# Ordering of the wrapped halo-row transfers against the convolutions in the four-slot ring, from the start-up prologue through the last phase

A Trainium2 kernel in raw Bass, reviewed for correctness before it was run.

## The reference

~~~python
import numpy as np
import jax
import jax.numpy as jnp
def _softmax(x, axis=-1):
    return jax.nn.softmax(x, axis=axis)
def _gelu(x):
    return jax.nn.gelu(x, approximate=True)
def _silu(x):
    return jax.nn.silu(x)
def _sigmoid(x):
    return jax.nn.sigmoid(x)
def _layernorm(x, axis=-1, eps=1e-5):
    m = jnp.mean(x, axis=axis, keepdims=True)
    v = jnp.var(x, axis=axis, keepdims=True)
    return (x - m) / jnp.sqrt(v + eps)
def _scatter_add(tgt, idx, src, axis=0):
    return tgt.at[idx].add(src)
def _segment_sum(src, seg, n):
    return jax.ops.segment_sum(src, seg, n)
kernel_name = 'mk_conv_preact_d4_conv_nchw16_536d5a'
def setup_inputs(seed: int = 0):
    np.random.seed(seed)
    _w = jnp.asarray
    def _rec_inputs():
        import jax
        import jax.numpy as jnp
        _gk = jax.random.key(seed)
        x = -9.26e-05 + 0.9999 * jax.random.normal(jax.random.fold_in(_gk, 1), (16, 16, 384, 384), jnp.float32)
        return x
    x = _rec_inputs()
    def _L0_conv_setup():
        import jax, jax.numpy as jnp
        import numpy as np
        B, CIN, COUT, K, H, W_SP = (16, 16, 16, 3, 384, 384)
        key = jax.random.key(seed)
        k1, k2 = jax.random.split(key)
        x = jax.random.normal(k1, (B, CIN, H, W_SP), dtype=jnp.float32)
        W = jax.random.normal(k2, (COUT, CIN, K, K), dtype=jnp.float32) * 0.05
        return {'x': x, 'W': W}
    _L0_conv_all = _L0_conv_setup()
    _L0_conv_in = {k: v for k, v in _L0_conv_all.items() if k in ('W', )}
    del _L0_conv_all
    def _L1_conv_setup():
        import jax, jax.numpy as jnp
        import numpy as np
        B, CIN, COUT, K, H, W_SP = (16, 16, 16, 3, 384, 384)
        key = jax.random.key(seed)
        k1, k2 = jax.random.split(key)
        x = jax.random.normal(k1, (B, CIN, H, W_SP), dtype=jnp.float32)
        W = jax.random.normal(k2, (COUT, CIN, K, K), dtype=jnp.float32) * 0.05
        return {'x': x, 'W': W}
    _L1_conv_all = _L1_conv_setup()
    _L1_conv_in = {k: v for k, v in _L1_conv_all.items() if k in ('W', )}
    del _L1_conv_all
    def _L2_conv_setup():
        import jax, jax.numpy as jnp
        import numpy as np
        B, CIN, COUT, K, H, W_SP = (16, 16, 16, 3, 384, 384)
        key = jax.random.key(seed)
        k1, k2 = jax.random.split(key)
        x = jax.random.normal(k1, (B, CIN, H, W_SP), dtype=jnp.float32)
        W = jax.random.normal(k2, (COUT, CIN, K, K), dtype=jnp.float32) * 0.05
        return {'x': x, 'W': W}
    _L2_conv_all = _L2_conv_setup()
    _L2_conv_in = {k: v for k, v in _L2_conv_all.items() if k in ('W', )}
    del _L2_conv_all
    def _L3_conv_setup():
        import jax, jax.numpy as jnp
        import numpy as np
        B, CIN, COUT, K, H, W_SP = (16, 16, 16, 3, 384, 384)
        key = jax.random.key(seed)
        k1, k2 = jax.random.split(key)
        x = jax.random.normal(k1, (B, CIN, H, W_SP), dtype=jnp.float32)
        W = jax.random.normal(k2, (COUT, CIN, K, K), dtype=jnp.float32) * 0.05
        return {'x': x, 'W': W}
    _L3_conv_all = _L3_conv_setup()
    _L3_conv_in = {k: v for k, v in _L3_conv_all.items() if k in ('W', )}
    del _L3_conv_all
    return {
        "x": x,
        "L0_conv_W": _L0_conv_in["W"],
        "L1_conv_W": _L1_conv_in["W"],
        "L2_conv_W": _L2_conv_in["W"],
        "L3_conv_W": _L3_conv_in["W"],
    }
def reference(x, L0_conv_W, L1_conv_W, L2_conv_W, L3_conv_W):
    import jax
    import jax.numpy as jnp
    def _L0_conv_ref(x, W):
        import jax, jax.numpy as jnp
        import numpy as np
        B, CIN, COUT, K, H, W_SP = (16, 16, 16, 3, 384, 384)
        b, cin, h, w = x.shape
        cout, _, kh, kw = W.shape
        mask = (x >= 0).astype(x.dtype)
        att = mask.reshape(b, cin, kh, h // kh, kw, w // kw).mean(axis=(3, 5))
        att = att.reshape(b, cin, kh * kw)
        att = kh * kw * jax.nn.softmax(att, axis=2) - 1.0
        att = 1.0 + jax.nn.sigmoid(att).reshape(b, cin, kh, kw)
        wmod = W[None, :, :, :, :] * att[:, None, :, :, :]
        def conv_one(xi, wi):
            return jax.lax.conv_general_dilated(xi[None], wi, window_strides=(1, 1), padding=[(1, 1), (1, 1)], dimension_numbers=('NCHW', 'OIHW', 'NCHW'))[0]
        y = jax.vmap(conv_one)(x, wmod)
        return y
    def _L1_conv_ref(x, W):
        import jax, jax.numpy as jnp
        import numpy as np
        B, CIN, COUT, K, H, W_SP = (16, 16, 16, 3, 384, 384)
        b, cin, h, w = x.shape
        cout, _, kh, kw = W.shape
        mask = (x >= 0).astype(x.dtype)
        att = mask.reshape(b, cin, kh, h // kh, kw, w // kw).mean(axis=(3, 5))
        att = att.reshape(b, cin, kh * kw)
        att = kh * kw * jax.nn.softmax(att, axis=2) - 1.0
        att = 1.0 + jax.nn.sigmoid(att).reshape(b, cin, kh, kw)
        wmod = W[None, :, :, :, :] * att[:, None, :, :, :]
        def conv_one(xi, wi):
            return jax.lax.conv_general_dilated(xi[None], wi, window_strides=(1, 1), padding=[(1, 1), (1, 1)], dimension_numbers=('NCHW', 'OIHW', 'NCHW'))[0]
        y = jax.vmap(conv_one)(x, wmod)
        return y
    def _L2_conv_ref(x, W):
        import jax, jax.numpy as jnp
        import numpy as np
        B, CIN, COUT, K, H, W_SP = (16, 16, 16, 3, 384, 384)
        b, cin, h, w = x.shape
        cout, _, kh, kw = W.shape
        mask = (x >= 0).astype(x.dtype)
        att = mask.reshape(b, cin, kh, h // kh, kw, w // kw).mean(axis=(3, 5))
        att = att.reshape(b, cin, kh * kw)
        att = kh * kw * jax.nn.softmax(att, axis=2) - 1.0
        att = 1.0 + jax.nn.sigmoid(att).reshape(b, cin, kh, kw)
        wmod = W[None, :, :, :, :] * att[:, None, :, :, :]
        def conv_one(xi, wi):
            return jax.lax.conv_general_dilated(xi[None], wi, window_strides=(1, 1), padding=[(1, 1), (1, 1)], dimension_numbers=('NCHW', 'OIHW', 'NCHW'))[0]
        y = jax.vmap(conv_one)(x, wmod)
        return y
    def _L3_conv_ref(x, W):
        import jax, jax.numpy as jnp
        import numpy as np
        B, CIN, COUT, K, H, W_SP = (16, 16, 16, 3, 384, 384)
        b, cin, h, w = x.shape
        cout, _, kh, kw = W.shape
        mask = (x >= 0).astype(x.dtype)
        att = mask.reshape(b, cin, kh, h // kh, kw, w // kw).mean(axis=(3, 5))
        att = att.reshape(b, cin, kh * kw)
        att = kh * kw * jax.nn.softmax(att, axis=2) - 1.0
        att = 1.0 + jax.nn.sigmoid(att).reshape(b, cin, kh, kw)
        wmod = W[None, :, :, :, :] * att[:, None, :, :, :]
        def conv_one(xi, wi):
            return jax.lax.conv_general_dilated(xi[None], wi, window_strides=(1, 1), padding=[(1, 1), (1, 1)], dimension_numbers=('NCHW', 'OIHW', 'NCHW'))[0]
        y = jax.vmap(conv_one)(x, wmod)
        return y
    def _gn(v, G=8, eps=1e-5):
        B_, C_, H_, W_ = v.shape
        g = v.reshape(B_, G, C_ // G, H_, W_)
        m = jnp.mean(g, axis=(2, 3, 4), keepdims=True)
        s = jnp.var(g, axis=(2, 3, 4), keepdims=True)
        return ((g - m) / jnp.sqrt(s + eps)).reshape(v.shape)
    def _ln_c(v, eps=1e-6):
        m = jnp.mean(v, axis=1, keepdims=True)
        s = jnp.var(v, axis=1, keepdims=True)
        return (v - m) / jnp.sqrt(s + eps)
    def _ln_t(v, eps=1e-5):
        m = jnp.mean(v, axis=-1, keepdims=True)
        s = jnp.var(v, axis=-1, keepdims=True)
        return (v - m) / jnp.sqrt(s + eps)
    def _to_tokens(v):
        B_, C_, H_, W_ = v.shape
        return v.reshape(B_, C_, H_ * W_).transpose(0, 2, 1)
    def _from_tokens(t, like):
        B_, C_, H_, W_ = like.shape
        return t.transpose(0, 2, 1).reshape(B_, C_, H_, W_)
    x = x + _L0_conv_ref(_gn(x), L0_conv_W)
    x = x + _L1_conv_ref(_gn(x), L1_conv_W)
    x = x + _L2_conv_ref(_gn(x), L2_conv_W)
    x = x + _L3_conv_ref(_gn(x), L3_conv_W)
    return x
_drawn_inputs = setup_inputs
def setup_inputs(seed=0):
    import zlib
    import numpy as np
    out = dict(_drawn_inputs(seed))
    spreads = {}
    factors = {}
    for name, (base, spread) in spreads.items():
        noise = np.random.default_rng([zlib.crc32(name.encode()), seed]).standard_normal(out[name].shape)
        drawn = base * np.exp(spread * noise) if base else spread * noise
        out[name] = jnp.asarray(drawn.astype(out[name].dtype))
    for name, factor in factors.items():
        out[name] = (out[name] * factor).astype(out[name].dtype)
    return out
~~~

## The kernel before

This version failed with a data race:

~~~text
RaceCondition: Single-core race (core 0)
WRITE(halo) without proper synchronization with prior op READ(halo) which is PE instruction #40, but this WRITE is only synchronized with PE instructions through #3. The current op is SDMA packets on HWDGE queue of SP (qSPDynamicHW) engines 0,1,2,3,4,5,6,7,8,9,10,11,12,13,14,15 (#321 on engine 0).
Prior Instruction I-11185 :  PE Matmult out=[dt.float32@ps_set:[[4096, 32], [1, 384]]] in=[dt.float16@halo_set:[[6176, 96], [1, 384]], dt.float16@wborder0_set:[[96, 96], [1, 32]]] start_tensor_calc=False stop_tensor_calc=False tile_size=(128, 32) tile_position=(0, 0) 
Current Instruction I-394 :  SP DMACopy out=[dt.float16@halo_set:[[6176, 32], [1, 1], [1, 386]]] in=[dt.float16@split_set+1203934:[[24704, 16], [6176, 2], [1, 386]]] queue=qSPDynamicHW mode=Copy oob_is_err=True cce_op=AluOpType.bypass single_packet=False ant_dge_precooked=False  update:S[halo_done3]+=16
~~~

~~~python
from contextlib import ExitStack
import concourse.bass as bass
from concourse import mybir
F32 = mybir.dt.float32
F16 = mybir.dt.float16
BF16 = mybir.dt.bfloat16
U8 = mybir.dt.uint8
ALU = mybir.AluOpType
ACT = mybir.ActivationFunctionType
AX = mybir.AxisListType
P = 128
B, C, H, W = 16, 16, 384, 384
L = 4
KK = 3
BR = P // C
NB = H // BR
TY = 4
NC = NB // TY
CH = TY * W
RING = 4
WP = W + 2
HS = BR * C * KK
GROUP = 2
GN = GROUP * H * W
AN = (H // KK) * (W // KK)
NR = KK * KK
EPS = 1e-5
WSCALE = 64.0
SMALL = 384
ROWS = []
for t in range(TY):
    inner = [(1, 2), (3, 4), (5, 6)]
    inner.insert(t, (0, 7))
    ROWS.append([r for pair in inner for r in pair])
NMASK = KK * TY * BR
CONSTS = 2 * P + NMASK + 2
MEAN_INCS = 2
PREP_INCS = 10
SCALE_INCS = 2
SPREAD_INCS = 5
WEIGHT_INCS = 2 * TY + 2
MODULATIONS = TY + 1
HALO_DMAS = 16
CHUNK_DMAS = 16
class Schedule:
    def __init__(self, mean_after, stats_after, counts, variances, splits):
        self.mean_after = mean_after
        self.stats_after = stats_after
        self.counts = counts
        self.variances = variances
        self.splits = splits
RESIDENT = Schedule(
    0, 8,
    {0: [0], 1: [1], 2: [2], 3: [3], 4: [4], 5: [5], 6: [6, 7], 7: [8]},
    {s: [2 * s - 2, 2 * s - 1] for s in range(1, 7)},
    {s: [s + RING] for s in range(NC)},
)
ARRIVING = Schedule(
    2, 9,
    {2: [0], 3: [1], 4: [2], 5: [3], 6: [4, 5], 7: [6, 7], 8: [8]},
    {3: [0, 1], 4: [2, 3], 5: [4, 5], 6: [6, 7], 7: [8, 9], 8: [10, 11]},
    {**{s: [s + RING] for s in range(NC - RING)}, 8: [], 9: [12, 13], 10: [14], 11: [15]},
)
SUM_LAG = 3
def build(nc, x_in, dense_in, border_in, const_in, out):
    with ExitStack() as ctx:
        def sb(name, shape, dt):
            return ctx.enter_context(nc.sbuf_tensor(name, shape, dt))
        def sem(name):
            return ctx.enter_context(nc.semaphore(name))
        img = [sb(f"image{p}", [P, NC * CH], F32) for p in range(2)]
        split = sb("split", [P, 2, RING * TY, WP], F16)
        halo = sb("halo", [96, RING * TY, WP], F16)
        normed = sb("normed", [P, CH], F32)
        wdense = [sb(f"wdense{p}", [P, 2, TY, HS], F16) for p in range(2)]
        wborder = [sb(f"wborder{p}", [96, KK * 2 * C], F16) for p in range(2)]
        dense = sb("dense", [P, TY, HS], F32)
        border = sb("border", [96, KK * 2 * C], F32)
        const = sb("const", [P, CONSTS], F32)
        zeros = sb("zeros", [C, 2 * WP], F16)
        over = sb("over", [P, TY * TY * (W // KK)], U8)
        dump = [sb(f"dump{i}", [P, CH], BF16) for i in range(3)]
        sums = [sb(f"sums{p}", [P, NC], F32) for p in range(2)]
        squares = sb("squares", [P, NC], F32)
        counts = sb("counts", [P, NR], F32)
        mean = sb("mean", [P, 1], F32)
        negmean = sb("negmean", [P, 1], F32)
        stats = sb("stats", [P, NC + NR], F32)
        var = sb("var", [P, 1], F32)
        vareps = sb("vareps", [P, 1], F32)
        scale = [sb(f"scale{p}", [P, 1], F32) for p in range(2)]
        shift = [sb(f"shift{p}", [P, 1], F32) for p in range(2)]
        top = sb("top", [P, 1], F32)
        att = [sb(f"att{i}", [P, NR], F32) for i in range(6)]
        esum = sb("esum", [P, 1], F32)
        erec = sb("erec", [P, 1], F32)
        spread = [sb(f"spread{i}", [P, TY, KK, BR], F32) for i in range(3)]
        ps = ctx.enter_context(nc.psum_tensor("ps", [P, 2, TY, 512], F32))
        group_m = const[:, 0:P]
        channel_m = const[:, P:2 * P]
        mask = const[:, 2 * P:2 * P + NMASK].rearrange("p (k t s) -> p k t s", k=KK, t=TY)
        neghalf = const[:, 2 * P + NMASK:2 * P + NMASK + 1]
        one = const[:, 2 * P + NMASK + 1:2 * P + NMASK + 2]
        const_loaded = sem("const_loaded")
        zeroed = sem("zeroed")
        loaded = [sem(f"loaded{i}") for i in range(4)]
        stored = [sem(f"stored{i}") for i in range(4)]
        fresh_summed = sem("fresh_summed")
        conv_done = sem("conv_done")
        banks_free = sem("banks_free")
        normed_done = sem("normed_done")
        high_done = sem("high_done")
        low_done = sem("low_done")
        halo_done = [sem(f"halo_done{i}") for i in range(RING)]
        mean_psum = sem("mean_psum")
        mean_ready = sem("mean_ready")
        counted = sem("counted")
        squared = sem("squared")
        stats_psum = sem("stats_psum")
        prep = sem("prep")
        scale_ready = sem("scale_ready")
        exps = sem("exps")
        spreaded = sem("spreaded")
        dense_loaded = sem("dense_loaded")
        modulated = sem("modulated")
        weights_ready = sem("weights_ready")
        def chunk(p, c):
            return img[p][:, c * CH:(c + 1) * CH]
        def max_zero(value):
            return max(value, 0) if isinstance(value, int) else value
        def rows4(ap):
            return ap.rearrange("p (b w) -> p b w", w=W)
        def ring_rows(part, slot):
            return split[:, part, slot * TY:(slot + 1) * TY, 1:1 + W]
        block = ctx.enter_context(nc.Block())
        @block.sync
        def _(sp):
            def transfer(p, c, image, store):
                for t in range(TY):
                    for q in reversed(range(BR // 2)):
                        a, b = ROWS[t][2 * q], ROWS[t][2 * q + 1]
                        row = (c * TY + t) * BR
                        tensor = out if store else x_in
                        dram = tensor[bass.ds(image, 1), :, row + a:row + b + 1:b - a, :].rearrange("i c s w -> (i c) s w")
                        sram = img[p][32 * q:32 * q + 32, c * CH + t * W:c * CH + (t + 1) * W]
                        if store:
                            sp.dma_start(dram, sram).then_inc(stored[c % 4], 16)
                        else:
                            sp.dma_start(sram, dram).then_inc(loaded[c % 4], 16)
            def store(p, c, pair, number):
                sp.wait_ge(banks_free, number + 3)
                transfer(p, c, 2 * pair + p, True)
            def load(p, c, pair):
                sp.wait_ge(stored[c % 4], 16 * CHUNK_DMAS * (3 * (2 * pair - 2 + p) + c // 4 + 1))
                transfer(p, c, 2 * pair + p, False)
            def send(c, t, side):
                slot = c % RING
                at = slot * TY + t
                to = (at + 1) % (RING * TY) if side == 0 else (at - 1) % (RING * TY)
                first = 32 * t + (1 if side == 0 else 0)
                both = split[first:first + 2 * C - 1:2, :, at, :]
                high = split[first:first + 2 * C - 1:2, 0, at, :]
                if c == 0 and t == 0 and side == 1:
                    side, to = 0, 0
                    both, high = zeros[:, :].rearrange("c (k w) -> c k w", k=2), zeros[:, 0:WP]
                if c == NC - 1 and t == TY - 1 and side == 0:
                    side, to = 1, at
                    both, high = zeros[:, :].rearrange("c (k w) -> c k w", k=2), zeros[:, 0:WP]
                sp.dma_start(halo[32 * side:32 * side + 32, to, :], both).then_inc(halo_done[slot], 16)
                sp.dma_start(halo[64 + side:64 + side + 2 * C - 1:2, to, :], high).then_inc(halo_done[slot], 16)
            def halo_sends(c, number):
                sp.wait_ge(high_done, number + 1)
                sp.wait_ge(low_done, number + 1)
                for t in range(TY):
                    for side in range(2):
                        if (t, side) != (TY - 1, 0):
                            send(c, t, side)
            def load_weights(layer, k):
                sp.wait_ge(weights_ready, WEIGHT_INCS * (k + 1))
                sp.dma_start(dense[:, :, :], dense_in[bass.ds(layer, 1), :, :].rearrange("l p (t n) -> (l p) t n", t=TY)).then_inc(dense_loaded, 16)
                sp.dma_start(border[:, :], border_in[bass.ds(layer, 1), :, :].rearrange("l p n -> (l p) n")).then_inc(dense_loaded, 16)
            def phase(sch, p, k, pair, layer_after, jobs):
                for i in range(NC):
                    if i == 2:
                        load_weights(layer_after, k)
                    for q in sch.splits[i]:
                        halo_sends(q % NC, 12 * k + q)
                        if q == i + RING:
                            for job, jp, c, which in jobs.get(i, []):
                                if job == "store":
                                    store(jp, c, which, 12 * k + c)
                                else:
                                    load(jp, c, which)
                        sp.wait_ge(conv_done, 12 * k + q - RING + 2)
                        send(q % NC, TY - 1, 0)
                    if i + RING not in sch.splits[i]:
                        for job, jp, c, which in jobs.get(i, []):
                            if job == "store":
                                store(jp, c, which, 12 * k + c)
                            else:
                                load(jp, c, which)
            sp.dma_start(const[:, :], const_in).then_inc(const_loaded, 16)
            sp.dma_start(dense[:, :, :], dense_in[0].rearrange("p (t n) -> p t n", t=TY)).then_inc(dense_loaded, 16)
            sp.dma_start(border[:, :], border_in[0]).then_inc(dense_loaded, 16)
            first = [(p, c) for p in range(2) for c in range(NC)][:-1]
            for n, (p, c) in enumerate(first[:16]):
                if n >= 4:
                    sp.wait_ge(fresh_summed, n - 3)
                transfer(p, c, p, False)
            sp.wait_ge(zeroed, 3)
            for q in range(RING):
                halo_sends(q, q)
                send(q, TY - 1, 0)
            for n, (p, c) in enumerate(first):
                if n >= 16:
                    sp.wait_ge(fresh_summed, n - 3)
                    transfer(p, c, p, False)
            def head(pair, missing):
                jobs = {0: [("load", 1, NC - 1, pair)]}
                if missing:
                    phase(ARRIVING, 0, 8 * pair, pair, 0, jobs)
                phase(RESIDENT, 1, 8 * pair + 1, pair, 1, {})
            def middle(pair):
                with sp.Fori(1, L - 1) as layer:
                    phase(RESIDENT, 0, 8 * pair + 2 * layer, pair, layer, {})
                    phase(RESIDENT, 1, 8 * pair + 2 * layer + 1, pair, layer + 1, {})
            def tail(pair, more):
                even = {i: [("store", 0, i, pair)] + ([("load", 0, i - 1, pair + 1)] if more and i else []) for i in range(NC)}
                odd = {i: [("store", 1, i, pair)] + ([("load", 1, i - 1, pair + 1)] if more and i else []) for i in range(NC)}
                if more:
                    odd[0].append(("load", 0, NC - 1, pair + 1))
                phase(RESIDENT, 0, 8 * pair + 6, pair, L - 1, even)
                phase(ARRIVING, 1, 8 * pair + 7, pair, 0, odd)
            with sp.Fori(0, B // 2 - 1) as pair:
                head(pair, True)
                middle(pair)
                tail(pair, True)
            head(B // 2 - 1, True)
            middle(B // 2 - 1)
            tail(B // 2 - 1, False)
            for i in range(4):
                sp.wait_ge(stored[i], 16 * CHUNK_DMAS * (NC // 4) * B)
        @block.scalar
        def _(act):
            def fresh(p, c, image):
                act.wait_ge(loaded[c % 4], 16 * CHUNK_DMAS * (3 * image + c // 4 + 1))
                act.wait_ge(fresh_summed, NC * image + c)
                nc.scalar.activation(dump[2][:, :], chunk(p, c), ACT.Identity,
                                     accum_out=sums[p][:, c:c + 1]).then_inc(fresh_summed, 1)
            def square(p, c, n):
                act.wait_ge(mean_ready, MEAN_INCS * (n + 1))
                act.wait_ge(squared, max_zero(NC * n + c - 1))
                nc.scalar.activation(dump[c % 2][:, :], chunk(p, c), ACT.Square, bias=negmean[:, :],
                                     accum_out=squares[:, c:c + 1]).then_inc(squared, 1)
            def normalise(p, c, number, free=None):
                if free is not None:
                    act.wait_ge(conv_done, free)
                act.wait_ge(low_done, number)
                nc.scalar.activation(normed[:, :], chunk(p, c), ACT.Identity, bias=shift[p][:, :],
                                     scale=scale[p][:, :]).then_inc(normed_done, 1)
                nc.scalar.activation(ring_rows(0, c % RING), rows4(chunk(p, c)), ACT.Identity, bias=shift[p][:, :],
                                     scale=scale[p][:, :]).then_inc(high_done, 1)
            def exp_shares(n):
                act.wait_ge(prep, PREP_INCS * n + 5)
                nc.scalar.activation(att[1][:, :], att[0][:, :], ACT.Exp, accum_out=esum[:, :]).then_inc(exps, 1)
            def exp_sigmoid(n):
                act.wait_ge(prep, PREP_INCS * n + 7)
                nc.scalar.activation(att[3][:, :], att[2][:, :], ACT.Exp, bias=one, scale=-float(NR)).then_inc(exps, 1)
            def phase(sch, p, k, sums_due):
                n = k + 1
                for i in range(NC):
                    if i == sch.stats_after:
                        exp_shares(n)
                        act.wait_ge(scale_ready, SCALE_INCS * (n + 1))
                    for q in sch.splits[i]:
                        normalise(p if q < NC else 1 - p, q % NC, 12 * k + q, 12 * k + q - RING + 1)
                    if i == sch.stats_after:
                        exp_sigmoid(n)
                    for fp, c, image in sums_due.get(i, []):
                        fresh(fp, c, image)
                    for c in sch.variances.get(i, []):
                        square(1 - p, c, n)
            act.wait_ge(const_loaded, 16)
            for c in range(NC):
                fresh(0, c, 0)
            for c in range(NC):
                square(0, c, 0)
            exp_shares(0)
            act.wait_ge(scale_ready, SCALE_INCS)
            act.wait_ge(zeroed, 3)
            for q in range(RING):
                normalise(0, q, q)
            exp_sigmoid(0)
            for c in range(NC - SUM_LAG):
                fresh(1, c, 1)
            def head(pair):
                phase(ARRIVING, 0, 8 * pair, {0: [(1, NC - 3, 2 * pair + 1)], 1: [(1, NC - 2, 2 * pair + 1), (1, NC - 1, 2 * pair + 1)]})
                phase(RESIDENT, 1, 8 * pair + 1, {})
            def middle(pair):
                with act.Fori(1, L - 1) as layer:
                    phase(RESIDENT, 0, 8 * pair + 2 * layer, {})
                    phase(RESIDENT, 1, 8 * pair + 2 * layer + 1, {})
            def tail(pair, more):
                even, odd = {}, {}
                if more:
                    even = {i: [(0, i - SUM_LAG, 2 * pair + 2)] for i in range(SUM_LAG, NC)}
                    odd = {i: [(1, i - SUM_LAG, 2 * pair + 3)] for i in range(SUM_LAG, NC)}
                    odd[0] = [(0, NC - 3, 2 * pair + 2)]
                    odd[1] = [(0, NC - 2, 2 * pair + 2), (0, NC - 1, 2 * pair + 2)]
                phase(RESIDENT, 0, 8 * pair + 6, even)
                if not more:
                    act.sem_inc(fresh_summed, NC)
                phase(ARRIVING, 1, 8 * pair + 7, odd)
            with act.Fori(0, B // 2 - 1) as pair:
                head(pair)
                middle(pair)
                tail(pair, True)
            head(B // 2 - 1)
            middle(B // 2 - 1)
            tail(B // 2 - 1, False)
        @block.vector
        def _(dve):
            def evacuate(p, c, number):
                dve.wait_ge(conv_done, number + 1)
                nc.vector.scalar_tensor_tensor(
                    out=rows4(chunk(p, c)), in0=ps[:, c % 2, :, 0:W], scalar=1.0 / WSCALE, in1=rows4(chunk(p, c)),
                    op0=ALU.mult, op1=ALU.add, accum_out=sums[p][:, c:c + 1]).then_inc(banks_free, 1)
            def low(c, number):
                dve.wait_ge(normed_done, number + 1)
                dve.wait_ge(high_done, number + 1)
                nc.vector.tensor_tensor(ring_rows(1, c % RING), rows4(normed[:, :]), ring_rows(0, c % RING),
                                        ALU.subtract).then_inc(low_done, 1)
            def take_mean(n, half):
                dve.wait_ge(mean_psum, n + 1)
                nc.vector.tensor_reduce(mean[:, :], ps[:, half, TY - 1, SMALL:SMALL + NC], AX.X, ALU.add).then_inc(mean_ready, 1)
                dve.wait_ge(mean_ready, MEAN_INCS * n + 1)
                nc.vector.tensor_scalar(negmean[:, :], mean[:, :], -1.0, None, ALU.mult).then_inc(mean_ready, 1)
            def count(p, r, n):
                v, h = divmod(r, KK)
                nb, w = NB // KK, W // KK
                dve.wait_ge(counted, NR * n + r)
                region = img[p][:, v * nb * W:(v + 1) * nb * W].rearrange("p (b w) -> p b w", w=W)[:, :, h * w:(h + 1) * w]
                nc.vector.tensor_scalar(over[:, :].rearrange("p (b w) -> p b w", w=w), region, mean[:, :], None,
                                        ALU.is_ge, ALU.add, accum_out=counts[:, r:r + 1]).then_inc(counted, 1)
            def take_stats(n, half):
                dve.wait_ge(stats_psum, n + 1)
                nc.vector.tensor_copy(stats[:, :], ps[:, half, TY - 1, SMALL:SMALL + NC + NR]).then_inc(prep, 1)
                dve.wait_ge(prep, PREP_INCS * n + 1)
                nc.vector.tensor_reduce(var[:, :], stats[:, 0:NC], AX.X, ALU.add).then_inc(prep, 1)
                dve.wait_ge(prep, PREP_INCS * n + 2)
                nc.vector.tensor_scalar(vareps[:, :], var[:, :], EPS, None, ALU.add).then_inc(prep, 1)
                nc.vector.tensor_reduce(top[:, :], stats[:, NC:NC + NR], AX.X, ALU.max).then_inc(prep, 1)
                dve.wait_ge(prep, PREP_INCS * n + 4)
                nc.vector.tensor_scalar(att[0][:, :], stats[:, NC:NC + NR], top[:, :], None, ALU.subtract).then_inc(prep, 1)
            def attention(n):
                dve.wait_ge(exps, 2 * n + 1)
                nc.vector.reciprocal(erec[:, :], esum[:, :]).then_inc(prep, 1)
                dve.wait_ge(prep, PREP_INCS * n + 6)
                nc.vector.tensor_scalar(att[2][:, :], att[1][:, :], erec[:, :], None, ALU.mult).then_inc(prep, 1)
                dve.wait_ge(exps, 2 * n + 2)
                nc.vector.tensor_scalar(att[4][:, :], att[3][:, :], 1.0, None, ALU.add).then_inc(prep, 1)
                dve.wait_ge(prep, PREP_INCS * n + 8)
                nc.vector.reciprocal(att[1][:, :], att[4][:, :]).then_inc(prep, 1)
                dve.wait_ge(prep, PREP_INCS * n + 9)
                nc.vector.tensor_scalar(att[5][:, :], att[1][:, :], WSCALE, WSCALE, ALU.mult, ALU.add).then_inc(prep, 1)
            def phase(sch, p, k):
                n = k + 1
                for i in range(NC):
                    evacuate(p, i, 12 * k + i)
                    if i == sch.mean_after:
                        take_mean(n, (i + 1) % 2)
                        dve.wait_ge(mean_ready, MEAN_INCS * (n + 1))
                    if i == sch.stats_after:
                        take_stats(n, (i + 1) % 2)
                    for q in sch.splits[i]:
                        low(q % NC, 12 * k + q)
                    if i == sch.stats_after:
                        attention(n)
                    for r in sch.counts.get(i, []):
                        count(1 - p, r, n)
            nc.vector.memset(split[:, :, :, :], 0.0).then_inc(zeroed, 1)
            nc.vector.memset(halo[:, :, :], 0.0).then_inc(zeroed, 1)
            nc.vector.memset(zeros[:, :], 0.0).then_inc(zeroed, 1)
            dve.sem_inc(banks_free, 2)
            take_mean(0, 0)
            dve.wait_ge(mean_ready, MEAN_INCS)
            for r in range(NR):
                count(0, r, 0)
            take_stats(0, 0)
            for q in range(RING):
                low(q, q)
            attention(0)
            with dve.Fori(0, B // 2) as pair:
                phase(ARRIVING, 0, 8 * pair)
                phase(RESIDENT, 1, 8 * pair + 1)
                with dve.Fori(1, L - 1) as layer:
                    phase(RESIDENT, 0, 8 * pair + 2 * layer)
                    phase(RESIDENT, 1, 8 * pair + 2 * layer + 1)
                phase(RESIDENT, 0, 8 * pair + 6)
                phase(ARRIVING, 1, 8 * pair + 7)
        @block.gpsimd
        def _(pool):
            def spread_attention(n):
                shape = [P, TY, KK, BR]
                value = att[5][:, :].rearrange("p (k x) -> p k x", k=KK)
                def by_ky(ky):
                    return (mask[:, ky, :, :].unsqueeze(2).to_broadcast(shape),
                            value[:, ky, :].unsqueeze(1).unsqueeze(3).to_broadcast(shape))
                base = SPREAD_INCS * n
                pool.wait_ge(prep, PREP_INCS * (n + 1))
                for ky in range(KK):
                    nc.gpsimd.tensor_tensor(spread[ky][:, :, :, :], *by_ky(ky), ALU.mult).then_inc(spreaded, 1)
                pool.wait_ge(spreaded, base + 3)
                nc.gpsimd.tensor_tensor(spread[0][:, :, :, :], spread[0][:, :, :, :], spread[1][:, :, :, :], ALU.add).then_inc(spreaded, 1)
                pool.wait_ge(spreaded, base + 4)
                nc.gpsimd.tensor_tensor(spread[0][:, :, :, :], spread[0][:, :, :, :], spread[2][:, :, :, :], ALU.add).then_inc(spreaded, 1)
                pool.wait_ge(spreaded, base + 5)
            def prepare(p, n):
                pool.wait_ge(prep, PREP_INCS * n + 3)
                nc.gpsimd.tensor_tensor(scale[p][:, :], vareps[:, :], neghalf, ALU.pow).then_inc(scale_ready, 1)
                pool.wait_ge(scale_ready, SCALE_INCS * n + 1)
                nc.gpsimd.tensor_tensor(shift[p][:, :], negmean[:, :], scale[p][:, :], ALU.mult).then_inc(scale_ready, 1)
                spread_attention(n)
                pool.wait_ge(dense_loaded, 32 * (n + 1))
                mods, ws = MODULATIONS * n, WEIGHT_INCS * n
                for t in range(TY):
                    factor = spread[0][:, t, :, :].rearrange("p x (q s) -> p (x q) s", s=2).unsqueeze(2)
                    factor = factor.to_broadcast([P, KK * BR // 2, C, 2])
                    d4 = dense[:, t, :].rearrange("p (a o s) -> p a o s", o=C, s=2)
                    h4 = wdense[p][:, 0, t, :].rearrange("p (a o s) -> p a o s", o=C, s=2)
                    nc.gpsimd.tensor_tensor(h4, d4, factor, ALU.mult).then_inc(weights_ready, 1)
                    nc.gpsimd.tensor_tensor(d4, d4, factor, ALU.mult).then_inc(modulated, 1)
                b4 = border[:, :].rearrange("p (x o s) -> p x o s", x=KK, s=2)
                bh4 = wborder[p][:, :].rearrange("p (x o s) -> p x o s", x=KK, s=2)
                value = att[5][0:96, :].rearrange("p (k x) -> p x k", k=KK)[:, :, 0:KK:2].unsqueeze(2).to_broadcast([96, KK, C, 2])
                nc.gpsimd.tensor_tensor(bh4, b4, value, ALU.mult).then_inc(weights_ready, 1)
                nc.gpsimd.tensor_tensor(b4, b4, value, ALU.mult).then_inc(modulated, 1)
                pool.wait_ge(weights_ready, ws + TY + 1)
                pool.wait_ge(modulated, mods + MODULATIONS)
                for t in range(TY):
                    nc.gpsimd.tensor_tensor(wdense[p][:, 1, t, :], dense[:, t, :], wdense[p][:, 0, t, :], ALU.subtract).then_inc(weights_ready, 1)
                pool.wait_ge(weights_ready, ws + 2 * TY + 1)
                nc.gpsimd.tensor_tensor(wborder[p][64:96, :], border[64:96, :], wborder[p][64:96, :], ALU.subtract).then_inc(weights_ready, 1)
                pool.wait_ge(weights_ready, ws + WEIGHT_INCS)
            pool.wait_ge(const_loaded, 16)
            prepare(0, 0)
            with pool.Fori(0, B // 2 * L) as m:
                prepare(1, 2 * m + 1)
                prepare(0, 2 * m + 2)
        @block.tensor
        def _(pe):
            def sum_means(p, n, half):
                nc.tensor.matmul(ps[:, half, TY - 1, SMALL:SMALL + NC], group_m, sums[p][:, :],
                                 start=True, stop=True).then_inc(mean_psum, 1)
            def sum_stats(n, half):
                pe.wait_ge(squared, NC * (n + 1))
                pe.wait_ge(counted, NR * (n + 1))
                nc.tensor.matmul(ps[:, half, TY - 1, SMALL:SMALL + NC], group_m, squares[:, :], start=True, stop=True)
                nc.tensor.matmul(ps[:, half, TY - 1, SMALL + NC:SMALL + NC + NR], channel_m, counts[:, :],
                                 start=True, stop=True).then_inc(stats_psum, 1)
            def convolve(p, c, number, guard=None):
                slot, half = c % RING, c % 2
                if c == 0:
                    pe.wait_ge(halo_done[0], 16 * HALO_DMAS * (number // RING + 1))
                if c < NC - 1:
                    pe.wait_ge(halo_done[(slot + 1) % RING], 16 * HALO_DMAS * ((number + 1) // RING + 1))
                pe.wait_ge(banks_free, number + 1)
                for t in range(TY):
                    if t == TY - 1 and guard is not None:
                        pe.wait_ge(*guard)
                    at = slot * TY + t
                    for kx in range(KK):
                        for w, v in ((1, 0), (0, 1), (0, 0)):
                            weights = wdense[p][:, w, t, kx * P:(kx + 1) * P]
                            nc.tensor.matmul(ps[:, half, t, 0:W], weights, split[:, v, at, kx:kx + W],
                                             start=(kx == 0 and w == 1), stop=False, skip_group_check=True)
                for kx in range(KK):
                    for t in range(TY):
                        last = nc.tensor.matmul(ps[32 * t:32 * t + 32, half, t, 0:W], wborder[p][:, kx * 2 * C:(kx + 1) * 2 * C],
                                                halo[:, slot * TY + t, kx:kx + W], start=False, stop=(kx == KK - 1), skip_group_check=True)
                last.then_inc(conv_done, 1)
            def phase(sch, p, k, wait_sums):
                n, g = k + 1, 12 * k
                pe.wait_ge(weights_ready, WEIGHT_INCS * (k + 1))
                for c in range(NC):
                    guard = None
                    if c == sch.mean_after + 1:
                        guard = (mean_ready, MEAN_INCS * n + 1)
                    if c == sch.stats_after + 1:
                        guard = (prep, PREP_INCS * n + 1)
                    convolve(p, c, g + c, guard)
                    if c == sch.mean_after:
                        pe.wait_ge(*wait_sums)
                        pe.wait_ge(banks_free, g + c + 2)
                        sum_means(1 - p, n, (c + 1) % 2)
                    if c == sch.stats_after:
                        pe.wait_ge(banks_free, g + c + 2)
                        sum_stats(n, (c + 1) % 2)
            def resident(p, k):
                phase(RESIDENT, p, k, (banks_free, 12 * k + 2))
            pe.wait_ge(const_loaded, 16)
            pe.wait_ge(fresh_summed, NC)
            sum_means(0, 0, 0)
            pe.wait_ge(mean_ready, 1)
            sum_stats(0, 0)
            pe.wait_ge(prep, 1)
            with pe.Fori(0, B // 2) as pair:
                phase(ARRIVING, 0, 8 * pair, (fresh_summed, NC * (2 * pair + 2)))
                resident(1, 8 * pair + 1)
                with pe.Fori(1, L - 1) as layer:
                    resident(0, 8 * pair + 2 * layer)
                    resident(1, 8 * pair + 2 * layer + 1)
                resident(0, 8 * pair + 6)
                phase(ARRIVING, 1, 8 * pair + 7, (fresh_summed, NC * (2 * pair + 3)))
def _layouts(weights):
    import numpy as np
    dense = np.zeros((L, BR // 2, C, 2, TY, KK, BR // 2, C, 2), np.float32)
    border = np.zeros((L, 96, KK, C, 2), np.float32)
    for layer, w in enumerate(weights):
        for t in range(TY):
            for si, ri in enumerate(ROWS[t]):
                for so, ro in enumerate(ROWS[t]):
                    ky = ri - ro + 1
                    if 0 <= ky < KK:
                        dense[layer, si // 2, :, si % 2, t, :, so // 2, :, so % 2] = w[:, :, ky, :].transpose(1, 2, 0)
        for side in range(2):
            taps = w[:, :, 2 * side, :].transpose(1, 2, 0)
            for part in range(2):
                border[layer, 32 * side + part:32 * side + 32:2, :, :, side] = taps
            border[layer, 64 + side:96:2, :, :, side] = taps
    return dense.reshape(L, P, TY * HS), border.reshape(L, 96, KK * 2 * C)
def _constants():
    import numpy as np
    part = np.arange(P)
    const = np.zeros((P, CONSTS), np.float32)
    channel = part % 32 // 2
    const[:, 0:P] = (channel[:, None] // GROUP == channel[None, :] // GROUP) / GN
    const[:, P:2 * P] = (channel[:, None] == channel[None, :]) / AN
    mask = np.zeros((P, KK, TY, BR), np.float32)
    for t in range(TY):
        for si, ri in enumerate(ROWS[t]):
            for so, ro in enumerate(ROWS[t]):
                if 0 <= ri - ro + 1 < KK:
                    mask[32 * (si // 2) + si % 2:32 * (si // 2) + 32:2, ri - ro + 1, t, so] = 1
    const[:, 2 * P:2 * P + NMASK] = mask.reshape(P, NMASK)
    const[:, 2 * P + NMASK] = -0.5
    const[:, 2 * P + NMASK + 1] = 1
    return const
def kernel(x, L0_conv_W, L1_conv_W, L2_conv_W, L3_conv_W):
    import numpy as np
    import concourse.bacc as bacc
    from concourse.bass_utils import run_bass_kernel_spmd
    nc = bacc.Bacc("TRN2", target_bir_lowering=False, num_devices=1, dynamic_dma_scratch_size=1024)
    dense, border = _layouts([np.asarray(w) for w in (L0_conv_W, L1_conv_W, L2_conv_W, L3_conv_W)])
    arrays = {"x_dram": np.ascontiguousarray(x), "dense_dram": dense, "border_dram": border, "const_dram": _constants()}
    args = [nc.dram_tensor(name, a.shape, mybir.dt.from_np(a.dtype), kind="ExternalInput").ap() for name, a in arrays.items()]
    out = nc.dram_tensor("out_dram", (B, C, H, W), F32, kind="ExternalOutput").ap()
    build(nc, *args, out)
    r = run_bass_kernel_spmd(nc, [arrays], core_ids=[0])
    return r.results[0]["out_dram"]
~~~

## The change

The kernel keeps two images resident and runs four residual group-norm and attention-modulated convolution layers over them, streaming normalised rows through a four-slot ring with separate halo rows. The last row of ring slot 3 wraps into position 0 of slot 0, which chunk 0 reads as its upper halo. The change makes the prologue hold that wrapped transfer until the first convolution has finished. This gives the prologue the rule the steady-state phases already apply before the same transfer.

~~~diff
--- before.py
+++ after.py
@@ -209,8 +209,10 @@
                 transfer(p, c, p, False)
             sp.wait_ge(zeroed, 3)
             for q in range(RING):
                 halo_sends(q, q)
+                if q == RING - 1:
+                    sp.wait_ge(conv_done, 1)
                 send(q, TY - 1, 0)
             for n, (p, c) in enumerate(first):
                 if n >= 16:
                     sp.wait_ge(fresh_summed, n - 3)
~~~

## The check

The check is the build for the chip, then a run in the instruction-level simulator with its race detector on. The run must end, and the outputs must be finite and agree with the reference within bounds. The ways it can end:

A. it passes
B. a data race: two accesses to the same memory (SBUF, PSUM or DRAM) that nothing orders, a PSUM bank conflict among them
C. a semaphore race: a wait that different increments can meet, or an increment or clear that is not ordered with a wait and can change what the wait sees
D. deadlock or hang: instructions wait on each other for ever, whether the build finds the cycle, the simulator stops, or the run times out
E. NaN or inf turns up in an output or on the way
F. wrong values: finite, but they differ from the reference by more than the check allows
G. a read of memory that was never written or still holds another tile's data, or an access out of bounds
H. the build refuses the kernel: no space, an operand or instruction that the hardware rules do not allow, or a check of the builder such as low-precision accumulation
I. the chip stops the program with an error

## The review, before the run

**The reported race.** In the prologue, `send(3, TY - 1, 0)` has `at = 15` and `to = 0`, so it overwrites `halo[0:32, 0, :]`. Chunk 0 reads that row, which holds the zeros sent by chunk 0. With `sp.wait_ge(conv_done, 1)`, SP issues the write only after `last.then_inc(conv_done, 1)` of convolution 0. That convolution had itself waited for `halo_done[0]`, so the write after the zeros is ordered too. The race is closed.

**Does the new wait block the start?** Convolution 0 needs `halo_done[0]` and `halo_done[1]` at 256, meaning 16 DMAs each from chunks 0 and 1. All are issued before the wait. It also needs ten `weights_ready` and one `banks_free`. The `weights_ready` ones come from image 0's loads (n < 12), four normalises and `exp_sigmoid(0)`, all ahead of ACT's `fresh(1, …)`; the `banks_free` one comes from DVE's `dve.sem_inc(banks_free, 2)`. The loads n = 16..22 are only delayed. Convolution 2 needs chunk 3's 16 DMAs, and these complete after convolution 0. No cycle here.

**Halo and split reuse in the phases.**
- Internal rows of number N follow `high_done`, which follows ACT's wait for `conv_done >= N - 3`. Convolution N-4 is therefore finished.
- Except for chunk 0, the t=0, side=1 row goes into the previous slot and needs only convolution N-5.
- The wrapped row needs convolution N-3, and `12 * k + q - RING + 2` asks for exactly that.
- A convolution waits for its own and, except for chunk 11, the next chunk's halo DMAs, so `split` is rewritten only after its own chunk's DMAs have read it.

**PSUM.** Convolution N waits for `banks_free >= N + 1`, which is the evacuation of N-2. The sums use the other half after `g + c + 2`. The guards on `mean_ready` and `prep` hold t=3 until DVE has read columns 384 and up. The first dense matmul starts each bank, and border matmuls only accumulate. Safe.

**Weights and statistics.** `prepare(n)` follows statistics taken in phase n-1, so PE has finished with `wdense[p]` of phase n-2. `load_weights` waits for all ten increments of the previous preparation. `squares`, `counts`, `negmean`, `att` and `scale` are chained through `stats_psum`, `prep` and `scale_ready`. Safe.

**Loads and stores.** Chunks c and c+4 share a semaphore. Each reload waits for its own store before chunk c+4 is stored. Each `fresh` wait precedes the next load on its semaphore, through `fresh_summed` for the start-up loads and through `high_done` for the loads in the phases. The final tail's unmatched `fresh_summed` wait is 12·17 = 204. It is covered by 192 sums plus `act.sem_inc(fresh_summed, NC)`.

**End of the run, the least trusted place.** Every phase, the last included, ends with `splits[11] = [15]`. SP then runs `sp.wait_ge(conv_done, 12 * k + q - RING + 2)`, which for q = 15 is 12k + 13. That is convolution 0 of the next phase, harmless while a next phase exists.

The last phase is `phase(ARRIVING, 1, 8 * pair + 7, …)` with pair = 7, so k = 63 and the wait is for 756 + 13 = 769. PE runs 8 pairs × 8 phases × 12 chunks = 768 convolutions, and each increments `conv_done` once. No other instruction increments it.

The other engines do supply their counts for these extra chunks. `high_done` and `low_done` reach 4 + 768 = 772, which satisfies `halo_sends(3, 771)`. ACT's matching `free` for q = 15 is 768, which is reachable. `store(1, 11, …)` is also issued first, since `banks_free` reaches 770 = 756 + 11 + 3.

SP then waits for 769 and never reaches the closing `stored` waits. Unlike `fresh_summed`, nothing compensates `conv_done`, and no condition skips the wrapped send in the last phase. The prologue wait of 1 is the same formula at k = -1; its other end, at k = 63, has no producer.

**Numerics and layout.** The fp16 high/low split, weight scaling by 64 and its removal at evacuation are untouched by the change. Nothing suggests NaN or an uninitialised read, since `split`, `halo` and `zeros` are memset and waited for.

A: 4%, B: 6%, C: 1%, D: 85%, E: 0%, F: 2%, G: 1%, H: 1%, I: 0%.

Forecast: D.

## The result

The version deadlocked.

~~~text
DeadlockException: Deadlock detected!
simulate(): machine quiescent with 5 timeline(s) still parked — deadlock:
  core 0 I-15501: parked on SemWait { wait: SyncWait { sync_type: semaphore, id: 97, ant_name: Some("barrier_Pool_Activation_PE_DVE_SP_release"), wait_mode: sem_ge_imm, wait_value: Some(1), wait_reg: None }, receive_overhead_ns: 4 }
  core 0 I-15503: parked on SemWait { wait: SyncWait { sync_type: semaphore, id: 97, ant_name: Some("barrier_Pool_Activation_PE_DVE_SP_release"), wait_mode: sem_ge_imm, wait_value: Some(1), wait_reg: None }, receive_overhead_ns: 12 }
  core 0 I-15505: parked on SemWait { wait: SyncWait { sync_type: semaphore, id: 97, ant_name: Some("barrier_Pool_Activation_PE_DVE_SP_release"), wait_mode: sem_ge_imm, wait_value: Some(1), wait_reg: None }, receive_overhead_ns: 11 }
  core 0 I-15509: parked on SemWait { wait: SyncWait { sync_type: semaphore, id: 96, ant_name: Some("barrier_Pool_Activation_PE_DVE_SP_gather"), wait_mode: sem_ge_imm, wait_value: Some(4), wait_reg: None }, receive_overhead_ns: 8 }
  core 0 I-7942: parked on SemWait { wait: SyncWait { sync_type: semaphore, id: 111, ant_name: Some("conv_done"), wait_mode: sem_ge_imm, wait_value: Some(769), wait_reg: None }, receive_overhead_ns: 0 }
  The program has branches, so an instruction said to be still to come may never run.
  Core 0: SP is stuck at I-7942 (DMACopy, kernel.py:169): conv_done (Sem111) is 768 and must be >= 769. Everything found on this core that adds to it has run; PE I-15492 (Matmult, kernel.py:481) is the last in program order.
  Core 0: ACT is stuck at I-15501 (EventSemaphore, just after kernel.py:263): barrier_Pool_Activation_PE_DVE_SP_release (Sem97) is 0 and must be >= 1. PL I-15510 (EventSemaphore) would add 4, but comes 1 instruction after I-15509, where PL is stuck.
  Core 0: DVE is stuck at I-15505 (EventSemaphore): barrier_Pool_Activation_PE_DVE_SP_release (Sem97) is 0 and must be >= 1. PL I-15510 (EventSemaphore) would add 4, but comes 1 instruction after I-15509, where PL is stuck.
  Core 0: PL is stuck at I-15509 (EventSemaphore): barrier_Pool_Activation_PE_DVE_SP_gather (Sem96) is 3 and must be >= 4. SP I-15506 (Drain) would add 1, but comes 5 instructions after I-7942, where SP is stuck.
  Core 0: PE is stuck at I-15503 (EventSemaphore): barrier_Pool_Activation_PE_DVE_SP_release (Sem97) is 0 and must be >= 1. PL I-15510 (EventSemaphore) would add 4, but comes 1 instruction after I-15509, where PL is stuck.
~~~

## The repair

A later version passed the same check. Against the failing version:

~~~diff
--- before.py
+++ after.py
@@ -179,7 +179,7 @@
                 sp.wait_ge(weights_ready, WEIGHT_INCS * (k + 1))
                 sp.dma_start(dense[:, :, :], dense_in[bass.ds(layer, 1), :, :].rearrange("l p (t n) -> (l p) t n", t=TY)).then_inc(dense_loaded, 16)
                 sp.dma_start(border[:, :], border_in[bass.ds(layer, 1), :, :].rearrange("l p n -> (l p) n")).then_inc(dense_loaded, 16)
-            def phase(sch, p, k, pair, layer_after, jobs):
+            def phase(sch, p, k, layer_after, jobs, last=False):
                 for i in range(NC):
                     if i == 2:
                         load_weights(layer_after, k)
@@ -191,8 +191,9 @@
                                     store(jp, c, which, 12 * k + c)
                                 else:
                                     load(jp, c, which)
-                        sp.wait_ge(conv_done, 12 * k + q - RING + 2)
-                        send(q % NC, TY - 1, 0)
+                        if not (last and q == NC + RING - 1):
+                            sp.wait_ge(conv_done, 12 * k + q - RING + 2)
+                            send(q % NC, TY - 1, 0)
                     if i + RING not in sch.splits[i]:
                         for job, jp, c, which in jobs.get(i, []):
                             if job == "store":
@@ -217,27 +218,25 @@
                 if n >= 16:
                     sp.wait_ge(fresh_summed, n - 3)
                     transfer(p, c, p, False)
-            def head(pair, missing):
-                jobs = {0: [("load", 1, NC - 1, pair)]}
-                if missing:
-                    phase(ARRIVING, 0, 8 * pair, pair, 0, jobs)
-                phase(RESIDENT, 1, 8 * pair + 1, pair, 1, {})
+            def head(pair):
+                phase(ARRIVING, 0, 8 * pair, 0, {0: [("load", 1, NC - 1, pair)]})
+                phase(RESIDENT, 1, 8 * pair + 1, 1, {})
             def middle(pair):
                 with sp.Fori(1, L - 1) as layer:
-                    phase(RESIDENT, 0, 8 * pair + 2 * layer, pair, layer, {})
-                    phase(RESIDENT, 1, 8 * pair + 2 * layer + 1, pair, layer + 1, {})
+                    phase(RESIDENT, 0, 8 * pair + 2 * layer, layer, {})
+                    phase(RESIDENT, 1, 8 * pair + 2 * layer + 1, layer + 1, {})
             def tail(pair, more):
                 even = {i: [("store", 0, i, pair)] + ([("load", 0, i - 1, pair + 1)] if more and i else []) for i in range(NC)}
                 odd = {i: [("store", 1, i, pair)] + ([("load", 1, i - 1, pair + 1)] if more and i else []) for i in range(NC)}
                 if more:
                     odd[0].append(("load", 0, NC - 1, pair + 1))
-                phase(RESIDENT, 0, 8 * pair + 6, pair, L - 1, even)
-                phase(ARRIVING, 1, 8 * pair + 7, pair, 0, odd)
+                phase(RESIDENT, 0, 8 * pair + 6, L - 1, even)
+                phase(ARRIVING, 1, 8 * pair + 7, 0, odd, last=not more)
             with sp.Fori(0, B // 2 - 1) as pair:
-                head(pair, True)
+                head(pair)
                 middle(pair)
                 tail(pair, True)
-            head(B // 2 - 1, True)
+            head(B // 2 - 1)
             middle(B // 2 - 1)
             tail(B // 2 - 1, False)
             for i in range(4):
~~~

## Which parts matter

Each of these was run through the same check:

- the repair without its part at lines 194 to 195 (from `sp.wait_ge(conv_done, 12 * k + q - RING + 2)`) of the failing version: deadlocked, as before

## Why

The cause is the wrapped send at the end of every `phase` on SP. It is emitted in the last phase too, where no later convolution exists to release it:

`sp.wait_ge(conv_done, 12 * k + q - RING + 2)`
`send(q % NC, TY - 1, 0)`

**The wait.** The last phase is `phase(ARRIVING, 1, 8 * pair + 7, pair, 0, odd)` in `tail(B // 2 - 1, False)`, so pair = 7 and k = 63. `ARRIVING.splits` ends with `11: [15]`, so its last trip has i = 11 and q = 15. The wait is 12·63 + 15 − 4 + 2 = 769. No other k and q in the program give 769. The trips for q = 12, 13 and 14 ask for 766, 767 and 768, which are reachable.

**The supply.** Only `last.then_inc(conv_done, 1)` in `convolve` raises `conv_done`. PE runs 8 pairs of 8 phases of 12 chunks, which is 768. Number 769 would be convolution 0 of a ninth pair.

**Order of events.** In SP's code this wait comes after the last store of chunk 11 and before the closing `stored` waits and SP's Drain. PE has no convolution left: the tool names its last Matmult, I-15492, as already run. SP therefore waits for an increment that no instruction provides; this is a missing producer, not a cycle.

SP is parked on the DMACopy at kernel.py:169. Counting back from the diff's line 179, that is the first `sp.dma_start` in `send`. Pool then waits for the end barrier's gather to reach 4. It holds 3, because SP's Drain comes after the stuck wait. ACT, DVE and PE wait for the release that Pool gives only after the gather. Those four are consequences.

**The change.** The new `sp.wait_ge(conv_done, 1)` in the prologue is not what hangs. Convolution 0 satisfies it, and the passing version keeps it. The wait in `phase` already stood in the version before, with the same counts. The race report stopped that version first, so by the code the hang was hidden behind it. The earlier version was not run past the race.

**The repair.** The guard `if not (last and q == NC + RING - 1):` skips both the wait and the send, for q = 15 of the final phase only. The new parameter `last=False` and the call with `last=not more` deliver the flag. The run without the guard at lines 194 to 195 deadlocked as before, so the guard decides, and the flag alone does nothing.

This is a cure. The skipped row is a halo for a chunk that no convolution reads. `halo_done[3]` loses 2 of its last 16 DMAs, but the last convolution to wait on it (number 766) needs only 192 full sets, and the skipped send belongs to the 193rd.

Dropping `pair` from `phase` and `missing` from `head` has nothing to do with the fault. The body of `phase` never used `pair`, and `missing` was always `True`.

**Not settled.** Skipping the wait but keeping the send was not run. Nor was a compensating increment of `conv_done` at the end of PE's program, in the manner of `act.sem_inc(fresh_summed, NC)`.

## On a chip

It would hang a chip too: SP would wait for 769 on a semaphore that stops at 768, and the kernel would not finish. This rests on the count in the code and on the Trainium skill's page "Debugging Trainium Hangs", which lists waits that can never be met among the usual causes of a kernel hang; no chip run is shown.

## The review in hindsight

The forecast was D, and the cause was the one the tool named. The deciding step was to carry the steady-state formula to its last trip, "which for q = 15 is 12k + 13", and compare 769 with "8 pairs × 8 phases × 12 chunks = 768 convolutions". The review also checked that SP could get that far. It showed that `high_done` and `low_done` reach 772, that ACT's `free` of 768 is reachable, and that the last store is issued first with `banks_free` at 770. That rules out an earlier stop at those waits.

It contrasted `conv_done` with `fresh_summed`, whose final wait of 204 the code covers with `act.sem_inc(fresh_summed, NC)`. That comparison showed that end-of-run compensation was missing for this one semaphore. It also placed the fault outside the edited lines, treating the prologue wait of 1 as sound, and the passing version bears that out by keeping it. No step of the review is contradicted by the runs.

## What to carry to other kernels

When a phase prefetches or sends ahead for the next one, put the last phase's loop values into every wait and compare the result with the total number of increments in the program. A wait that leans on the following phase needs different handling on the final trip, such as a condition that skips it. If an increment is added to meet it instead, check that this increment still comes after the accesses the wait protects have completed. A reported race can stop a run long before a later hang, so after fixing it, count the waits through to the end of the program.
